# A change to a kernel

A Trainium2 kernel in raw Bass. Each change is traced through the code before it is run; then its result is given, and at the end why.

## The inputs

From the reference program:

~~~python
kernel_name = 'mk_adj_resnorm_d4_adj_256_80f1c6'
~~~

The reference program's inputs, by name, type and shape:

~~~text
x: float32 [128, 64, 256]
adj: float32 [64, 64]
L0_gnn_Wc: float32 [256, 256]
L0_gnn_bc: float32 [256]
L0_gnn_g1: float32 [256]
L0_gnn_be1: float32 [256]
L0_gnn_Wq: float32 [256, 256]
L0_gnn_Wk: float32 [256, 256]
L0_gnn_Wv: float32 [256, 256]
L0_gnn_Wo: float32 [256, 256]
L0_gnn_bo: float32 [256]
L0_gnn_g2: float32 [256]
L0_gnn_be2: float32 [256]
L0_gnn_W1: float32 [256, 512]
L0_gnn_b1: float32 [512]
L0_gnn_W2: float32 [512, 256]
L0_gnn_b2: float32 [256]
L0_gnn_g3: float32 [256]
L0_gnn_be3: float32 [256]
L1_gnn_Wg0: float32 [256, 256]
L1_gnn_bg0: float32 [256]
L1_gnn_Wg1: float32 [256, 256]
L1_gnn_bg1: float32 [256]
L1_gnn_Wih: float32 [4, 1024, 256]
L1_gnn_Whh: float32 [4, 1024, 256]
L1_gnn_bih: float32 [4, 1024]
L1_gnn_bhh: float32 [4, 1024]
L2_gnn_W1: float32 [512, 256]
L2_gnn_b1: float32 [512]
L2_gnn_g1: float32 [512]
L2_gnn_be1: float32 [512]
L2_gnn_W2: float32 [256, 512]
L2_gnn_b2: float32 [256]
L2_gnn_g2: float32 [256]
L2_gnn_be2: float32 [256]
L3_gnn_Wq: float32 [256, 128]
L3_gnn_bq: float32 [128]
L3_gnn_Wk: float32 [256, 128]
L3_gnn_bk: float32 [128]
L3_gnn_Wv: float32 [256, 128]
L3_gnn_bv: float32 [128]
L3_gnn_Wo: float32 [128, 256]
L3_gnn_bo: float32 [256]
L3_gnn_alpha: float32 []
L3_gnn_gamma: float32 []
~~~

## The kernel

This version passes the check below. Parts that the changes do not touch are left out, as marked.

~~~python
from contextlib import ExitStack
import concourse.bass as bass
from concourse import mybir
ALU = mybir.AluOpType
ACT = mybir.ActivationFunctionType
F32 = mybir.dt.float32
F32R = mybir.dt.float32r
AX_X = mybir.AxisListType.X
P = 128
BATCH, NODES, D = 128, 64, 256
TOKENS = BATCH * NODES
KD = D // P
# ... lines 13 to 19 left out
EPS = 1e-5
# ... lines 21 to 24 left out
GROUP = 256
STREAMS = 4
TILES = GROUP // P
TURNS = TOKENS // GROUP // STREAMS
# ... lines 29 to 36 left out
class Chain:
    def __init__(self, eng, sem, per_turn=0):
        self.eng, self.sem, self.per_turn = eng, sem, per_turn
        self.base, self.n = 0, 0
    def turn(self, i):
        assert self.n in (0, self.per_turn), (self.n, self.per_turn)
        self.base, self.n = i * self.per_turn, 0
    def at(self, i, n):
        self.base, self.n = i * self.per_turn, n
    def step(self, ins):
        ins.then_inc(self.sem, 1)
        self.n += 1
    def settle(self):
        self.eng.wait_ge(self.sem, self.base + self.n)
    def end(self):
        assert self.n == self.per_turn, (self.n, self.per_turn)
# ... lines 53 to 72 left out
def build_program(nc, ctx, t, out_rows):
    def sb(name, shape):
        return ctx.enter_context(nc.sbuf_tensor(name, shape, F32))
    def sem(name):
        return ctx.enter_context(nc.semaphore(name))
    phase_sems = []
    def psem(name):
        phase_sems.append(nc.alloc_semaphore(name))
        return phase_sems[-1]
    def sems(name, n=STREAMS):
        return [psem(f"{name}{s}") for s in range(n)]
    def end_phase():
        nc.clear_and_free_semaphores(list(phase_sems))
        phase_sems.clear()
        nc.all_engine_barrier()
    H = sb("H", [P, KD, BATCH, NODES])
    Hflat = H[:].rearrange("p k b n -> p k (b n)")
# ... lines 90 to 106 left out
    MB = HID2 // P
    bn1_col = sb("bn1_col", [P, 3, MB])
    bn2_col = sb("bn2_col", [P, 3, KD])
# ... lines 110 to 113 left out
    bn1_ss = sb("bn1_ss", [P, 2, MB])
    bn2_ss = sb("bn2_ss", [P, 2, KD])
    minus_half = sb("minus_half", [P, 16])
    eps_tile = sb("eps_tile", [P, TILES])
    bn_mv = sb("bn_mv", [P, MB, 2])
    bn_tmp = sb("bn_tmp", [P, 3, MB])
# ... lines 120 to 126 left out
    NJ = 2 * TILES
# ... lines 128 to 132 left out
    H2 = upper.enter_context(nc.sbuf_tensor("H2", [P, KD, BATCH, NODES], F32))
# ... lines 134 to 212 left out
    def rows_of_group(view, s, turn):
        return view[bass.ds(turn * STREAMS + s, 1)].rearrange("g p t d -> (g p) t d")
    def columns_of(state, s, turn):
        return state[:, :, bass.ds((turn * STREAMS + s) * GROUP, GROUP)]
    x_rows, out_view = group_rows(t["x"]), group_rows(out_rows)
    state0, state1 = (group_rows(v) for v in state_rows)
    S = range(STREAMS)
    def raw(v):
        return v.bitcast(F32)
    PASSES = ((0, 0), (1, 0), (0, 1))
    def exact_mm(pe, out, lhsT, rhs, start, stop):
        for n, (a, b) in enumerate(PASSES):
# ... lines 225 to 234 stand in the diff
        return t[name].partition_broadcast(P)
    LN_STATS = 2 * TILES - 1
    def ln_statistics(dve, c, y, s, ready):
        for n in range(TILES):
            c.step(dve.bn_stats(ln_stats[:, s, n, :], y[:, n, :]))
        c.settle()
        alone(dve, waits_passed)
        for n in range(TILES):
            ins = dve.bn_aggr(ln_mv[:, s, n, :], ln_stats[:, s, n, :])
            if n < TILES - 1:
                c.step(ins)
        ins.then_inc(ready, 1)
    def ln_reciprocal(pool, c, s, ready, rstd, count):
        pool.wait_ge(ready, count)
        c.step(pool.tensor_tensor(ln_veps[:, s, :], ln_mv[:, s, :, 1], eps_tile[:, 0:TILES], ALU.add))
        c.settle()
        pool.tensor_tensor(ln_rstd[:, s, :], ln_veps[:, s, :], minus_half[:, 0:TILES], ALU.pow).then_inc(rstd, 1)
    LN_SHIFT = 3
    def ln_reciprocal_and_shift(pool, c, s, ready, rstd, count):
        pool.wait_ge(ready, count)
        c.step(pool.tensor_tensor(ln_veps[:, s, :], ln_mv[:, s, :, 1], eps_tile[:, 0:TILES], ALU.add))
        c.step(pool.tensor_tensor(ln_shift[:, s, :], zeros[:], ln_mv[:, s, :, 0], ALU.subtract))
        c.settle()
        c.step(pool.tensor_tensor(ln_rstd[:, s, :], ln_veps[:, s, :], minus_half[:, 0:TILES], ALU.pow))
        c.settle()
        pool.tensor_tensor(ln_shift[:, s, :], ln_shift[:, s, :], ln_rstd[:, s, :], ALU.mult).then_inc(rstd, 1)
    def ln_apply(act, y, s, rstd, count):
        act.wait_ge(rstd, count)
        for n in range(TILES):
            ins = act.activation(y[:, n, :], y[:, n, :], ACT.Identity, bias=ln_shift[:, s, n:n + 1],
                                 scale=ln_rstd[:, s, n:n + 1])
        return ins
    LN_AFFINE = 2 * TILES
    def ln_affine(dve, c, y, s, g, be, ready, rstd, count, ready_count=None):
        dve.wait_ge(ready, count if ready_count is None else ready_count)
# ... lines 270 to 274 left out
        for n in range(TILES):
            ins = dve.scalar_tensor_tensor(out=y[:, n, :], in0=y[:, n, :], scalar=ln_rstd[:, s, n:n + 1], in1=be,
# ... lines 277 to 280 left out
    class Steps:
        def __init__(self, eng, name, per_slot):
            self.per_slot = per_slot
            total = sum(per_slot.values())
            self.chains = [Chain(eng, x, total) for x in sems(name)]
        def enter(self, s, slot, turn):
            c = self.chains[s]
            c.at(turn, sum(n for k, n in self.per_slot.items() if k < slot))
            return c
# ... lines 290 to 309 left out
    zeroed = psem("zeroed")
    small_steps = psem("small_steps")
    small_mm = psem("small_mm")
    pool_made = psem("pool_made")
    s_loaded = psem("s_loaded")
    adj_loaded = psem("adj_loaded")
    scal_loaded = psem("scal_loaded")
    deg_ready = psem("deg_ready")
    sq_ready = psem("sq_ready")
    tr_ready = psem("tr_ready")
    p_ready = psem("p_ready")
    squared = psem("squared")
    q_ready = psem("q_ready")
    w0_hi = psem("w0_hi")
    w0_split = psem("w0_split")
    pool_steps, sums_asked, spread_asked = psem("pool_steps"), psem("sums_asked"), psem("spread_asked")
    spread_done = psem("spread_done")
    refine_made = psem("refine_made")
    tables_made, lnorm_ready, late_made = psem("tables_made"), psem("lnorm_ready"), psem("late_made")
# ... lines 329 to 353 left out
    (xr0_loaded, mixed, mixed_ready, product_done, turned, fm_hi, fm_ready,
     var_ready, rstd_ready, x_ready, biased_ready, qkv_done, qkv_ready, sc_done, sc_ready, exp_ready, at_ready,
     atT_ready, up_done, gelu_ready, var2_ready, rstd2_ready, y_made, yx_ready, y_ready, y_stored) = (sems(n) for n in
# ... lines 357 to 368 left out
        sp={2: 56, 4: 68, 18: 122})
    with nc.Block() as block:
        @block.sync
        def _(sp):
# ... lines 373 to 382 left out
            sp.dma_start(tiles_of(xs[0]), rows_of_group(x_rows, 0, 0)).then_inc(xs_loaded[0], 16)
            for dst, name in ((Wc, "Wc"), (Wq, "Wq"), (Wk, "Wk"), (Wv, "Wv"), (Wo, "Wo"), (W1, "W1"), (W2, "W2")):
                sp.dma_start(dst, t[name]).then_inc(w0_loaded, 16)
            for dst, name in ((bc, "bc"), (g1, "g1"), (be1, "be1"), (bo, "bo"), (g2, "g2"), (be2, "be2"),
                              (b2, "b2"), (g3, "g3"), (be3, "be3")):
                sp.dma_start(dst, rows(name)).then_inc(w0_loaded, 16)
            for s in range(1, STREAMS):
                sp.dma_start(tiles_of(xs[s]), rows_of_group(x_rows, s, 0)).then_inc(xs_loaded[s], 16)
            for dst, name in ((lstm_b2[:, 0], "lstm_bih"), (lstm_b2[:, 1], "lstm_bhh"), (b1_col[:], "b1"),
                              (bn1_col[:], "bn1"), (bn2_col[:], "bn2"), (qk3_bias[:], "qk3b"), (col[:, 8:10], "bg0")):
                sp.dma_start(dst, t[name]).then_inc(small_loaded, 16)
            sp.dma_start(bv3_col[:], t["bv3"]).then_inc(small_loaded, 16)
# ... lines 395 to 398 left out
            def stage(s, slot, turn):
                if slot == 2 and not (isinstance(turn, int) and turn == TURNS - 1):
                    sp.wait_ge(x_ready[s], 2 * turn + 1)
                    sp.dma_start(xs_t[s], rows_of_group(x_rows, s, turn + 1)).then_inc(xs_loaded[s], 16)
# ... lines 403 to 415 left out
        def _(pool):
# ... lines 417 to 469 left out
            steps = Steps(pool, "l0_pool", {1: 1, 11: 1})
            tail = Steps(pool, "l0_pool_tail", {15: 1, 17: LN_SHIFT})
# ... lines 472 to 496 left out
        def _(act):
# ... lines 498 to 501 left out
            def stage(s, slot, turn):
# ... lines 503 to 515 left out
                if slot == 7:
                    act.wait_ge(sc_ready[s], turn + 1)
                    for j in range(2 * NJ):
                        ins = act.activation(attn[s][:, j, :], score_blocks(s)[:, j // NJ, j % NJ, :], ACT.Exp,
                                             bias=sm_max[:, s, j:j + 1])
# ... lines 521 to 531 left out
                if slot == 14:
                    act.wait_ge(up_done[s], turn + 1)
                    for m in range(HID0 // P):
                        ins = act.activation(mT[s][:, m, :], up_ps(s)[:, m, :], ACT.Gelu, bias=b1_col[:, m:m + 1])
# ... lines 536 to 540 left out
        def _(dve):
# ... lines 542 to 608 left out
            steps = Steps(dve, "l0_dve", {1: 1 + LN_STATS, 2: LN_AFFINE, 8: 2, 11: 1 + LN_STATS,
                                          12: LN_AFFINE - 1})
            tail = Steps(dve, "l0_dve_tail", {15: 1 + LN_STATS, 16: LN_AFFINE - 1, 17: LN_STATS})
# ... lines 612 to 806 left out
    with nc.Block() as block:
        @block.sync
        def _(sp):
            for s in ORDER:
                sp.dma_start(xg_t[s], rows_of_group(state0, s, 0)).then_inc(xg_loaded[s], 16)
            sp.dma_start(wstage[1], t["whh"][1]).then_inc(stage_loaded[1], 16)
            with sp.Fori(0, TURNS - 1) as turn:
                for s in ORDER:
                    sp.wait_ge(ga_done[s], turn + 1)
                    sp.dma_start(xg_t[s], rows_of_group(state0, s, turn + 1)).then_inc(xg_loaded[s], 16)
        @block.scalar
        def _(act):
            act.wait_ge(gcn_loaded, 3 * 16)
            act.activation(wg_r[:, 0], gcn_raw, ACT.Copy).then_inc(wg_hi, 1)
            ahead(act, gcn_ready)
            with act.Fori(0, TURNS) as turn:
                for s in ORDER:
                    act.wait_ge(ga_done[s], turn + 1)
                    act.activation(graph_order(zg[s][:, 0]), mixed_by_graph(s), ACT.Copy).then_inc(zg_hi[s], 1)
                for s in ORDER:
                    act.wait_ge(tg_ready[s], KD * turn + KD)
                    act.activation(h1[s][:, 0], tg_f[s], ACT.Relu).then_inc(h1_hi[s], 1)
                for s in ORDER:
                    act.wait_ge(gb_done[s], turn + 1)
                    for k in range(KD):
                        ins = act.activation(columns_of(Hflat, s, turn)[:, k, :].rearrange("p (n g i) -> p g n i",
                                                                                           n=TILES, g=2),
                                             mixed_by_graph(s)[:, :, TILES * k:TILES * k + TILES, :], ACT.Relu)
                    ins.then_inc(gcn_ready[s], 1)
# ... lines 836 to 901 left out
    LS = 2
# ... lines 903 to 909 left out
    for _ in range(LS):
# ... lines 911 to 924 left out
    l2w2_r = wslot[L2_SLOTS[1]].rearrange("p h (m n) -> p h m n", m=MB)
# ... lines 926 to 931 left out
    class Step:
# ... lines 933 to 945 left out
        def part(self, v):
            return v[:, :, 0:self.cols]
# ... lines 948 to 964 left out
    for n, after in enumerate((FIRST_OF[1] + 2, FIRST_OF[1] + 6, FIRST_OF[2] + 2, FIRST_OF[3], FIRST_OF[3] + 4,
                               FIRST_OF[4], FIRST_OF[4] + 4), 1):
        for k in range(KD):
            SPLIT_AFTER.setdefault(after, []).append((n, k))
    (gates_done, act_done, ig_ready, cell_ready, tanh_ready, hid_ready, x_hi, x_ready, dve_steps) = (
        sems("lstm_" + n, LS) for n in ("gates", "act", "ig", "cell", "tanh", "hid", "xhi", "xr", "dve"))
    w_hi, w_ready = psem("w_hi"), psem("w_ready")
    with nc.Block() as block:
        @block.sync
        def _(sp):
            for dst, name in ((Wq3, "Wq3"), (Wk3, "Wk3"), (Wv3, "Wv3"), (Wo3, "Wo3")):
                sp.dma_start(dst, t[name]).then_inc(l3_loaded, 16)
            sp.dma_start(bo3, rows("bo3")).then_inc(l3_loaded, 16)
            for n, (name, p, _) in enumerate(MATRICES):
                if n >= 2:
                    sp.wait_ge(w_ready, KD * (n - 1))
                    sp.dma_start(wstage[n % 2], t[name][p]).then_inc(stage_loaded[n % 2], 16)
            sp.wait_ge(w_ready, KD * (L2_WEIGHTS - 1))
            for k, name in enumerate(("L2W1", "L2W2")):
                halves = t[name].rearrange("p a b -> p (a b)")
                sp.dma_start(wstage[L2_WEIGHTS % 2][:, k, :], halves).then_inc(stage_loaded[L2_WEIGHTS % 2], 16)
        @block.scalar
        def _(act):
            def split_weights(n, k):
                act.wait_ge(stage_loaded[n % 2], 16 * (n // 2 + 1) + (16 if n == L2_WEIGHTS else 0))
                act.activation(wslot[slots_of(n)[k]][:, 0, :], wstage[n % 2][:, k, :], ACT.Copy).then_inc(w_hi, 1)
            def split_x(x):
# ... lines 992 to 994 left out
                act.activation(x.as_window(xin[x.s][:, 0]), x.window(), ACT.Copy).then_inc(x_hi[x.s], 1)
# ... lines 996 to 999 left out
            for n, x in enumerate(steps_l):
# ... lines 1001 to 1003 left out
                if x.nth:
                    act.wait_ge(hid_ready[s], x.nth)
                for a, q in enumerate(x.gates):
                    if q == SIGM_F:
                        act.wait_ge(ig_ready[s], sum(1 for y in steps_l[:n + 1] if y.s == s and y.j))
                    if q == SIGM_O:
                        act.wait_ge(cell_ready[s], x.nth + 1)
                        act.activation(x.part(bg), x.part(cell[s]), ACT.Tanh).then_inc(tanh_ready[s], 1)
                    act.wait_ge(gates_done[s], gb + a + 1)
                    for m in range(KD):
                        ins = act.activation(into[q][:, m, 0:x.cols], gate_ps(q, m, x.cols),
                                             ACT.Tanh if q == TANH_G else ACT.Sigmoid,
                                             bias=lstm_bias[:, x.p - 1, 2 * q + m:2 * q + m + 1])
                    ins.then_inc(act_done[s], 1)
# ... lines 1018 to 1022 left out
        def _(dve):
# ... lines 1024 to 1028 left out
            def split_x(x):
                dve.wait_ge(x_hi[x.s], x.nth + 1)
                dve.tensor_tensor(x.as_window(xin[x.s][:, 1]), x.window(), x.as_window(raw(xin[x.s][:, 0])),
                                  ALU.subtract).then_inc(x_ready[x.s], 1)
# ... lines 1033 to 1036 left out
            chains = [Chain(dve, dve_steps[s]) for s in range(LS)]
            for n, x in enumerate(steps_l):
# ... lines 1039 to 1042 left out
                if x.j == 0:
                    dve.tensor_tensor(cl, bi, bg, ALU.mult).then_inc(cell_ready[s], 1)
                else:
                    dve.tensor_tensor(bi, bi, bg, ALU.mult).then_inc(ig_ready[s], 1)
# ... lines 1047 to 1051 left out
                dve.wait_ge(tanh_ready[s], x.nth + 1)
# ... lines 1053 to 1068 left out
        def _(pe):
            for n, x in enumerate(steps_l):
                s, before = x.s, steps_l[n - 1] if n else None
                pe.wait_ge(w_ready, READY["whh" if x.j else "wih", x.p - 1])
                pe.wait_ge(x_ready[s], x.nth + 1)
                if x.j:
                    pe.wait_ge(hid_ready[s], x.nth)
                operands = [("wih", xin, k) for k in range(KD)] + [("whh", hin, k) for k in range(KD) if x.j]
                for q in x.gates:
                    if before and q in before.gates:
                        pe.wait_ge(act_done[before.s], before.gates_before + before.gates.index(q) + 1)
                    for m in range(KD):
                        f = slice((q * KD + m) * P, (q * KD + m + 1) * P)
                        for a, (name, src, k) in enumerate(operands):
                            w = wslot[SLOTS[name, x.p - 1][k]]
                            mm = exact_mm(pe, gate_ps(q, m, x.cols), lambda h: w[:, h, f],
                                          lambda h: src[s][:, h, k, 0:x.cols], a == 0, a == len(operands) - 1)
                    mm.then_inc(gates_done[s], 1)
    end_phase()
    upper.close()
    upper = ctx.enter_context(ExitStack())
    H2 = upper.enter_context(nc.sbuf_tensor("H2_state", [P, KD, BATCH, NODES], F32))
    H2flat = H2[:].rearrange("p k b n -> p k (b n)")
    H2_words = H2[:].rearrange("p k b n -> p (k b n)")
    cb = region(arena[:, W3_WORDS:])
# ... lines 1094 to 1107 stand in the diff
        act={0: 0, 2: 17, 3: 26, 4: 42},
# ... lines 1109 to 1136 stand in the diff
            for s in S:
                sp.dma_start(ys_t[s], rows_of_group(state0, s, 0)).then_inc(ys_loaded[s], 16)
            def stage(s, slot, turn):
                if slot == 3:
                    sp.wait_ge(l1_ready[s], turn + 1)
                    sp.dma_start(rows_of_group(state1, s, turn), ys_t[s]).then_inc(l1_stored[s], 16)
                if slot == 5 and not (isinstance(turn, int) and turn == TURNS - 1):
                    sp.wait_ge(l1_stored[s], 16 * turn + 16)
                    alone(sp, waits_passed)
# ... lines 1146 to 1156 stand in the diff
            weave(pool, TURNS, plan2, "pool", stage)
            pool.wait_ge(bn1_var, 1)
            pool.tensor_tensor(bn_tmp[:, 2, 0:MB], bn_tmp[:, 1, 0:MB], minus_half[:, 0:MB], ALU.pow)\
                .then_inc(bn1_pow, 1)
        @block.scalar
        def _(act):
            ahead(act, h2_kept, by=2)
            def stage(s, slot, turn):
                if slot == 0:
                    act.wait_ge(h_turned[s], turn + 1)
                    act.activation(hs_f[s], columns_of(Hflat, s, turn), ACT.Copy).then_inc(hs_ready[s], 1)
                if slot == 2:
                    ln_apply(act, ys_t[s], s, l1_rstd[s], turn + 1).then_inc(l1_ready[s], 1)
                if slot == 3:
                    act.wait_ge(g2_done[s], turn + 1)
                    act.activation(graph_order(ag[s][:, 0]), mixed_by_graph(s), ACT.Copy).then_inc(ag_hi[s], 1)
                if slot == 4:
                    act.wait_ge(up2_done[s], turn + 1)
                    alone(act, waits_passed)
                    act.activation(columns_of(Hflat, s, turn), feature_major(s, 0), ACT.Copy).then_inc(h2_kept[s], 1)
                    act.activation(columns_of(H2flat, s, turn), feature_major(s, 1), ACT.Copy)\
                       .then_inc(h2_kept[s], 1)
            weave(act, TURNS, plan2, "act", stage)
# ... lines 1180 to 1185 stand in the diff
                    dve.wait_ge(h_turned[s], turn + 2)
                    dve.wait_ge(ys_loaded[s], 16 * turn + 16)
                    c.step(dve.tensor_tensor(ys_t[s], token_major(s, 0), ys_t[s], ALU.add))
                    c.settle()
                    ln_statistics(dve, c, ys_t[s], s, l1_var[s])
                if slot == 3:
                    dve.wait_ge(ag_hi[s], turn + 1)
                    dve.tensor_tensor(graph_order(ag[s][:, 1]), mixed_by_graph(s), graph_order(raw(ag[s][:, 0])),
# ... lines 1194 to 1199 stand in the diff
                            dve.bn_stats(bn_stats1[:, KD * h + m, bass.ds((turn * STREAMS + s) * 6, 6)],
                                         columns_of(state, s, turn)[:, m, :]).then_inc(st_taken[s], 1)
# ... lines 1202 to 1208 stand in the diff
            def stage(s, slot, turn):
                if slot == 1:
                    pe.wait_ge(hs_ready[s], turn + 1)
                    pe.wait_ge(h2_kept[s], 2 * turn + 2)
                    for n in range(TILES):
# ... lines 1214 to 1220 left out
                if slot == 4:
                    pe.wait_ge(ag_ready[s], turn + 1)
                    for m in range(MB):
                        for k in range(KD):
                            mm = exact_mm(pe, feature_major(s, m // KD)[:, m % KD, :],
# ... lines 1226 to 1228 left out
            weave(pe, TURNS, plan2, "pe", stage)
    end_phase()
    eb = region(arena[:, W3_WORDS:])
    WIDE = 2 * GROUP
    WIDES = TOKENS // WIDE
# ... lines 1234 to 1245 stand in the diff
        b = KD * (g % (8 // KD))
# ... lines 1247 to 1326 stand in the diff
    v3 = [db(TILES, ATT3) for _ in S]
    bd3 = [db(TILES, P) for _ in S]
    atT3 = [db(TILES, P) for _ in S]
    hs3 = [db(KD, GROUP) for _ in S]
    rf_t = [tiles_of(v.rearrange("p a n -> p (a n)")) for v in qk3]
    x3_t, x3b_t, xr_t, y3_t = ([tiles_of(v) for v in b] for b in (x3, x3b, xr, xT3))
    xT3_f = [blocks_of(v) for v in xT3]
    (xr_loaded, hn_ready, h9_turned, var9, rstd9, x3_ready, x3b_ready, x3_turned, xT3_ready, qk3_done, qk3_ready,
     v3_done, v3_ready, sc3_done, sc3_ready, exp3_ready, at3_ready, at3_turned, atT3_ready, o3_done, o3T_ready,
     wo3_done, rf_ready, child_done, y3_ready, stored) = (sems("l3_" + n) for n in
                                                          ("xr", "hn", "ht", "var", "rstd", "x3", "x3b", "xt",
# ... lines 1338 to 1344 stand in the diff
        act={0: 8, 2: 27, 3: 29, 4: 34, 5: 38, 7: 38, 9: 43, 10: 45, 13: 57},
        dve={1: 23, 6: 35, 8: 42, 11: 47, 12: 51},
        pool={1: 23, 3: 28, 12: 51},
        sp={10: 33, 13: 57})
    with nc.Block() as block:
# ... lines 1350 to 1360 stand in the diff
                    sp.dma_start(rows_of_group(out_view, s, turn), y3_t[s]).then_inc(stored[s], 16)
            weave(sp, TURNS, plan4, "sp", stage)
            for s in S:
# ... lines 1364 to 1382 stand in the diff
                    for m in range(KD):
                        ins = act.activation(hs3[s][:, m, :], columns_of(Hflat, s, turn)[:, m, :],
# ... lines 1385 to 1391 stand in the diff
                    act.activation(xT3_f[s], feature_major(s, 1), ACT.Copy).then_inc(xT3_ready[s], 1)
                if slot == 4:
                    act.wait_ge(qk3_done[s], turn + 1)
                    for m in range(2):
                        ins = act.activation(qk3[s][:, m, :], feature_major(s, 0)[:, m, :], ACT.Identity,
                                             bias=qk3_bias[:, m:m + 1], scale=1.0 if m else float(ATT3) ** -0.5)
                    ins.then_inc(qk3_ready[s], 1)
                if slot == 5:
                    act.wait_ge(v3_done[s], turn + 1)
                    act.activation(v3[s], token_major(s, 1, ATT3), ACT.Copy).then_inc(v3_ready[s], 1)
                if slot == 7:
                    act.wait_ge(sc3_ready[s], turn + 1)
                    for n in range(TILES):
                        ins = act.activation(bd3[s][:, n, :], token_major(s, 0, P)[:, n, :], ACT.Exp,
                                             bias=sm_max[:, s, n:n + 1])
                    ins.then_inc(exp3_ready[s], 1)
                if slot == 9:
                    act.wait_ge(at3_turned[s], turn + 1)
                    act.activation(atT3[s], token_major(s, 0, P), ACT.Copy).then_inc(atT3_ready[s], 1)
                if slot == 10:
                    act.wait_ge(o3_done[s], turn + 1)
# ... lines 1413 to 1422 stand in the diff
            def stage(s, slot, turn):
                c = (steps if slot < 12 else tail).enter(s, slot, turn)
                if slot == 1:
                    dve.wait_ge(h9_turned[s], turn + 2)
                    dve.wait_ge(xr_loaded[s], 16 * turn + 16)
                    c.step(dve.tensor_tensor(x3_t[s], token_major(s, 0), xr_t[s], ALU.add))
                    c.settle()
                    ln_statistics(dve, c, x3_t[s], s, var9[s])
# ... lines 1431 to 1434 left out
                if slot == 8:
                    dve.wait_ge(exp3_ready[s], turn + 1)
                    c.step(dve.tensor_reduce(sm_sum[:, s, 0:TILES], bd3[s], AX_X, ALU.add))
                    c.settle()
                    c.step(dve.reciprocal(sm_inv[:, s, 0:TILES], sm_sum[:, s, 0:TILES]))
                    c.settle()
                    dve.tensor_tensor(bd3[s], bd3[s], sm_inv[:, s, 0:TILES].unsqueeze(2).to_broadcast([P, TILES, P]),
                                      ALU.mult).then_inc(at3_ready[s], 1)
                if slot == 11:
                    dve.wait_ge(wo3_done[s], turn + 1)
                    dve.wait_ge(x3b_ready[s], turn + 1)
                    dve.tensor_tensor(rf_t[s], token_major(s, 0), x3b_t[s], ALU.add).then_inc(rf_ready[s], 1)
                if slot == 12:
# ... lines 1448 to 1458 stand in the diff
                if slot == 1:
                    pe.wait_ge(hn_ready[s], turn + 1)
                    pe.wait_ge(rf_ready[s], turn + 1)
                    for n in range(TILES):
# ... lines 1463 to 1466 left out
                if slot == 3:
                    pe.wait_ge(x3_ready[s], turn + 1)
                    for n in range(TILES):
                        for k in range(KD):
                            mm = pe.transpose(feature_major(s, 1)[:, k, n * P:(n + 1) * P],
                                              x3_t[s][:, n, k * P:(k + 1) * P], ident[:])
# ... lines 1473 to 1559 left out
~~~

## The check

Each version is built for the chip and then run in the instruction-level simulator with its race detector on. The run must end, and the outputs must be finite and agree with the reference within bounds. A version can fail by a data race, a semaphore race, a deadlock, NaN or inf, wrong values, a read of memory that it has not written, or a refusal by the build. The simulator fills memory that was never written with NaN and refuses most reads of bytes that still belong to an earlier tile.

## Change 1, to the kernel above

~~~diff
--- before.py
+++ after.py
@@ -225,10 +225,10 @@
             mm = pe.matmul(out, lhsT(a), rhs(b), start=start and n == 0, stop=stop and n == len(PASSES) - 1)
         return mm
     waits_passed = sem("waits_passed")
-    small_loaded = sem("small_loaded")
-    w0_loaded = sem("w0_loaded")
+    small_loaded = psem("small_loaded")
+    w0_loaded = psem("w0_loaded")
     gcn_loaded = sem("gcn_loaded")
-    xs_loaded = [sem(f"xs_loaded{s}") for s in range(STREAMS)]
+    xs_loaded = sems("xs_loaded")
     stage_loaded = [sem(f"stage_loaded{n}") for n in range(2)]
     l3_loaded = sem("l3_loaded")
     def rows(name):
@@ -1094,14 +1094,17 @@
     hs, ys = ([cb(G2) for _ in S] for _ in range(2))
     hs_f = [blocks_of(v) for v in hs]
     ys_t = [tiles_of(v) for v in ys]
-    bn_stats1 = cb(MB, STREAMS * TURNS * 6)
+    BN1_WORDS = STREAMS * TURNS * 6
+    BN1_EARLY = STREAMS * (TURNS - 1) * 6
+    EARLY_TOKENS = float((TURNS - 1) * STREAMS * GROUP)
+    bn_stats1 = cb(MB, BN1_WORDS + 3)
     cr = region(R[:, 0:4 * 2 * GATES * D])
     ag = [cr(2, KD, GROUP) for _ in S]
     (hs_ready, ys_loaded, h_turned, l1_var, l1_rstd, l1_ready, l1_stored, g2_done, ag_hi, ag_ready, up2_done,
      h2_kept, st_taken) = (sems(n) for n in
                            ("hs_ready", "ys_loaded", "h_turned", "l1_var", "l1_rstd", "l1_ready", "l1_stored",
                             "g2_done", "ag_hi", "ag_ready", "up2_done", "h2_kept", "st_taken"))
-    bn1_var, bn1_pow, bn_steps = (psem(n) for n in ("bn1_var", "bn1_pow", "bn_steps"))
+    bn1_var, bn1_pow, bn_steps, bn1_count = (psem(n) for n in ("bn1_var", "bn1_pow", "bn_steps", "bn1_count"))
     plan2 = dict(
         period=48, lead=(0, 13, 21, 30),
         pe={1: 1, 3: 21, 4: 35},
@@ -1109,28 +1112,28 @@
         dve={1: 3, 3: 26, 5: 47},
         pool={1: 7},
         sp={3: 24, 5: 36})
-    def fold_batch_norm(dve, c, stats, cols, ss, blocks, ready, made, biased):
+    def early_statistics(dve, c, stats, early, words, m):
+        c.step(dve.bn_aggr(bn_mv[:, m, :], stats[:, m, 0:early]))
+        c.settle()
+        c.step(dve.tensor_copy(stats[:, m, words + 1:words + 2], bn_mv[:, m, 0:1]))
+        c.step(dve.tensor_scalar(stats[:, m, words + 2:words + 3], bn_mv[:, m, 1:2], EARLY_TOKENS, None, ALU.mult))
+    def fold_batch_norm(dve, c, stats, early, cols, ss, blocks, ready, made):
+        c.settle()
         for m in range(blocks):
-            c.step(dve.bn_aggr(bn_mv[:, m, :], stats[:, m, :]))
+            c.step(dve.bn_aggr(bn_mv[:, m, :], stats[:, m, early:]))
         c.settle()
         mv = bn_mv[:, 0:blocks, :]
-        if biased:
-            c.step(dve.tensor_scalar(bn_tmp[:, 0, 0:blocks], mv[:, :, 0], -1.0, None, ALU.mult))
-        else:
-            c.step(dve.tensor_tensor(bn_tmp[:, 0, 0:blocks], mv[:, :, 0], cols[:, 0, :], ALU.add))
-        c.step(dve.tensor_scalar(bn_tmp[:, 1, 0:blocks], mv[:, :, 1], EPS, None, ALU.add))
+        dve.tensor_scalar(bn_tmp[:, 1, 0:blocks], mv[:, :, 1], EPS, None, ALU.add).then_inc(ready, 1)
+        c.step(dve.tensor_tensor(bn_tmp[:, 0, 0:blocks], mv[:, :, 0], cols[:, 0, :], ALU.add))
         c.settle()
-        dve.sem_inc(ready, 1)
-        if not biased:
-            c.step(dve.tensor_tensor(bn_tmp[:, 0, 0:blocks], cols[:, 0, :], bn_tmp[:, 0, 0:blocks], ALU.subtract))
-            c.settle()
+        c.step(dve.tensor_tensor(bn_tmp[:, 0, 0:blocks], cols[:, 0, :], bn_tmp[:, 0, 0:blocks], ALU.subtract))
+        c.settle()
         dve.wait_ge(made, 1)
         c.step(dve.tensor_tensor(ss[:, 0, :], bn_tmp[:, 2, 0:blocks], cols[:, 1, :], ALU.mult))
         c.settle()
         c.step(dve.tensor_tensor(bn_tmp[:, 0, 0:blocks], bn_tmp[:, 0, 0:blocks], ss[:, 0, :], ALU.mult))
         c.settle()
-        c.step(dve.tensor_tensor(ss[:, 1, :], bn_tmp[:, 0, 0:blocks], cols[:, 2, :], ALU.add))
-        c.settle()
+        return dve.tensor_tensor(ss[:, 1, :], bn_tmp[:, 0, 0:blocks], cols[:, 2, :], ALU.add)
     with nc.Block() as block:
         @block.sync
         def _(sp):
@@ -1146,11 +1149,10 @@
                     sp.wait_ge(g2_done[s], turn + 1)
                     sp.dma_start(ys_t[s], rows_of_group(state0, s, turn + 1)).then_inc(ys_loaded[s], 16)
             weave(sp, TURNS, plan2, "sp", stage)
-            for s in S:
-                sp.wait_ge(l1_stored[s], 16 * TURNS)
         @block.gpsimd
         def _(pool):
             steps = Steps(pool, "p7_pool", {1: LN_SHIFT})
+            pool.memset(bn_stats1[:, :, BN1_WORDS:BN1_WORDS + 1], EARLY_TOKENS).then_inc(bn1_count, 1)
             def stage(s, slot, turn):
                 if slot == 1:
                     ln_reciprocal_and_shift(pool, steps.enter(s, slot, turn), s, l1_var[s], l1_rstd[s], turn + 1)
@@ -1180,6 +1182,7 @@
         @block.vector
         def _(dve):
             steps = Steps(dve, "p7_dve", {1: 1 + LN_STATS})
+            early = Chain(dve, bn_steps)
             def stage(s, slot, turn):
                 c = steps.enter(s, slot, turn)
                 if slot == 1:
@@ -1194,6 +1197,11 @@
                                       ALU.subtract)\
                        .then_inc(ag_ready[s], 1)
                 if slot == 5:
+                    if isinstance(turn, int) and turn == TURNS - 1:
+                        if s == STREAMS - 1:
+                            for x in S:
+                                dve.wait_ge(st_taken[x], MB * (TURNS - 1))
+                        early_statistics(dve, early, bn_stats1, BN1_EARLY, BN1_WORDS, STREAMS - 1 - s)
                     for h, state in enumerate((Hflat, H2flat)):
                         dve.wait_ge(h2_kept[s], 2 * turn + h + 3)
                         for m in range(KD):
@@ -1202,7 +1210,9 @@
             weave(dve, TURNS, plan2, "dve", stage)
             for s in S:
                 dve.wait_ge(st_taken[s], MB * TURNS)
-            fold_batch_norm(dve, Chain(dve, bn_steps), bn_stats1, bn1_col, bn1_ss, MB, bn1_var, bn1_pow, False)
+            dve.wait_ge(bn1_count, 1)
+            early.step(fold_batch_norm(dve, early, bn_stats1, BN1_EARLY, bn1_col, bn1_ss, MB, bn1_var, bn1_pow))
+            early.settle()
         @block.tensor
         def _(pe):
             ahead(pe, h_turned)
@@ -1234,12 +1244,15 @@
     BUFS = 2
     KH = MB // 2
     rf32 = [eb(MB, WIDE) for _ in range(BUFS)]
-    bn_stats2 = eb(KD, WIDES * 6)
+    BN2_WORDS = WIDES * 6
+    BN2_EARLY = (WIDES - BUFS) * 6
+    bn_stats2 = eb(KD, BN2_WORDS + 3)
     er = region(R[:, 0:4 * 2 * GATES * D])
     rr = [er(2, MB, WIDE) for _ in range(BUFS)]
-    relu_half, split_half, read_half, out2_ready, st2_taken, split_steps = (
+    relu_part, split_part, read_half, out2_part, st2_taken, split_steps = (
         sems("wide_" + n, BUFS) for n in ("relu", "split", "read", "out", "stats", "steps"))
-    bn2_var, bn2_pow, bn_steps2 = psem("bn2_var"), psem("bn2_pow"), psem("bn_steps2")
+    bn2_var, bn2_pow, bn_steps2, bn2_done = psem("bn2_var"), psem("bn2_pow"), psem("bn_steps2"), psem("bn2_done")
+    last_read, bn2_count = psem("last_read"), psem("bn2_count")
     def wide_cols(state, g):
         return state[:, :, g * WIDE:(g + 1) * WIDE]
     def wide_out(g):
@@ -1247,80 +1260,6 @@
         return ps[:, b:b + KD, :]
     def nth(g):
         return g // BUFS
-    with nc.Block() as block:
-        @block.gpsimd
-        def _(pool):
-            pool.wait_ge(bn2_var, 1)
-            pool.tensor_tensor(bn_tmp[:, 2, 0:KD], bn_tmp[:, 1, 0:KD], minus_half[:, 0:KD], ALU.pow)\
-                .then_inc(bn2_pow, 1)
-        @block.scalar
-        def _(act):
-            def relu(g):
-                b = g % BUFS
-                for h in range(2):
-                    if nth(g):
-                        act.wait_ge(split_half[b], 2 * nth(g) - 1 + h)
-                    for m in range(KH * h, KH * h + KH):
-                        state = (Hflat, H2flat)[m // KD]
-                        ins = act.activation(rf32[b][:, m, :], wide_cols(state, g)[:, m % KD, :], ACT.Relu,
-                                             bias=bn1_ss[:, 1, m:m + 1], scale=bn1_ss[:, 0, m:m + 1])
-                    ins.then_inc(relu_half[b], 1)
-            def evict(g):
-                b = g % BUFS
-                act.wait_ge(relu_half[b], 2 * nth(g) + 2)
-                act.wait_ge(read_half[b], 2 * nth(g) + 2)
-                act.activation(wide_cols(Hflat, g), wide_out(g), ACT.Copy).then_inc(out2_ready[b], 1)
-            for g in range(BUFS):
-                relu(g)
-            for g in range(WIDES):
-                if g + BUFS < WIDES:
-                    relu(g + BUFS)
-                evict(g)
-        @block.vector
-        def _(dve):
-            chains = [Chain(dve, split_steps[b]) for b in range(BUFS)]
-            def split(g):
-                b = g % BUFS
-                c = chains[b]
-                for h in range(2):
-                    k = slice(KH * h, KH * h + KH)
-                    dve.wait_ge(relu_half[b], 2 * nth(g) + h + 1)
-                    if nth(g):
-                        dve.wait_ge(read_half[b], 2 * nth(g) - 1 + h)
-                    c.step(dve.tensor_scalar(rr[b][:, 0, k, :], rf32[b][:, k, :], 1.0, None, ALU.mult))
-                    c.settle()
-                    dve.tensor_tensor(rr[b][:, 1, k, :], rf32[b][:, k, :], raw(rr[b][:, 0, k, :]), ALU.subtract)\
-                       .then_inc(split_half[b], 1)
-            def stats(g):
-                b = g % BUFS
-                dve.wait_ge(out2_ready[b], nth(g) + 1)
-                for m in range(KD):
-                    dve.bn_stats(bn_stats2[:, m, 6 * g:6 * g + 6],
-                                 wide_cols(Hflat, g)[:, m, :]).then_inc(st2_taken[b], 1)
-            for g in range(BUFS):
-                split(g)
-            for g in range(WIDES):
-                if g + BUFS < WIDES:
-                    split(g + BUFS)
-                stats(g)
-            for b in range(BUFS):
-                dve.wait_ge(st2_taken[b], KD * WIDES // BUFS)
-            fold_batch_norm(dve, Chain(dve, bn_steps2), bn_stats2, bn2_col, bn2_ss, KD, bn2_var, bn2_pow, False)
-        @block.tensor
-        def _(pe):
-            for g in range(WIDES):
-                b = g % BUFS
-                if g >= 8 // KD:
-                    pe.wait_ge(out2_ready[b], nth(g - 8 // KD) + 1)
-                for h in range(2):
-                    pe.wait_ge(split_half[b], 2 * nth(g) + h + 1)
-                    for m in range(KD):
-                        for k in range(KH * h, KH * h + KH):
-                            mm = exact_mm(pe, wide_out(g)[:, m, :],
-                                          lambda q: l2w2_r[:, q, k, m * P:(m + 1) * P],
-                                          lambda q: rr[b][:, q, k, :], k == 0, k == MB - 1)
-                    mm.then_inc(read_half[b], 1)
-    end_phase()
     db = region(H2_words)
     x3, xT3, x3b, xr = ([db(G2) for _ in S] for _ in range(4))
     qk3 = [db(2, GROUP) for _ in S]
@@ -1338,7 +1277,6 @@
                                                            "xT", "qkd", "qkr", "vd", "vr", "scd", "scr", "exr",
                                                            "atr", "att", "atT", "od", "oT", "wod", "rfr", "chd",
                                                            "y3", "stored"))
-    var9b, rstd9b = sems("l3_var_b"), sems("l3_rstd_b")
     plan4 = dict(
         period=34, lead=(0, 8, 17, 26),
         pe={1: 19, 3: 28, 4: 30, 5: 32, 6: 35, 9: 42, 10: 44, 11: 46, 12: 48},
@@ -1350,11 +1288,13 @@
         @block.sync
         def _(sp):
             ahead(sp, stored, by=16)
+            for b in range(BUFS):
+                sp.wait_ge(relu_part[b], MB * WIDES // BUFS)
             for s in S:
                 sp.dma_start(xr_t[s], rows_of_group(state1, s, 0)).then_inc(xr_loaded[s], 16)
             def stage(s, slot, turn):
                 if slot == 10 and not (isinstance(turn, int) and turn == TURNS - 1):
-                    sp.wait_ge(var9[s], turn + 1)
+                    sp.wait_ge(var9[s], 2 * turn + 1)
                     sp.dma_start(xr_t[s], rows_of_group(state1, s, turn + 1)).then_inc(xr_loaded[s], 16)
                 if slot == 13:
                     sp.wait_ge(y3_ready[s], turn + 1)
@@ -1364,19 +1304,51 @@
                 sp.wait_ge(stored[s], 16 * TURNS + 16)
         @block.gpsimd
         def _(pool):
+            pool.memset(bn_stats2[:, :, BN2_WORDS:BN2_WORDS + 1], EARLY_TOKENS).then_inc(bn2_count, 1)
+            pool.wait_ge(bn2_var, 1)
+            pool.tensor_tensor(bn_tmp[:, 2, 0:KD], bn_tmp[:, 1, 0:KD], minus_half[:, 0:KD], ALU.pow)\
+                .then_inc(bn2_pow, 1)
             steps, tail = Steps(pool, "p9_pool", {1: LN_SHIFT}), Steps(pool, "p9_pool_tail", {12: LN_SHIFT})
             def stage(s, slot, turn):
                 if slot == 1:
-                    ln_reciprocal_and_shift(pool, steps.enter(s, slot, turn), s, var9[s], rstd9[s], turn + 1)
+                    ln_reciprocal_and_shift(pool, steps.enter(s, slot, turn), s, var9[s], rstd9[s], 2 * turn + 1)
                 if slot == 12:
-                    ln_reciprocal_and_shift(pool, tail.enter(s, slot, turn), STREAMS + s, var9b[s], rstd9b[s],
-                                            turn + 1)
+                    ln_reciprocal_and_shift(pool, tail.enter(s, slot, turn), STREAMS + s, var9[s], rstd9[s],
+                                            2 * turn + 2)
                 if slot == 3:
                     pool.wait_ge(x3_ready[s], turn + 1)
                     pool.tensor_tensor(x3b_t[s], x3_t[s], over_tiles(bo3), ALU.add).then_inc(x3b_ready[s], 1)
             weave(pool, TURNS, plan4, "pool", stage)
         @block.scalar
         def _(act):
+            def relu(g):
+                b = g % BUFS
+                for h in range(2):
+                    if nth(g):
+                        act.wait_ge(split_part[b], MB * (nth(g) - 1) + KH * h + KH)
+                    for m in range(KH * h, KH * h + KH):
+                        state = (Hflat, H2flat)[m // KD]
+                        act.activation(rf32[b][:, m, :], wide_cols(state, g)[:, m % KD, :], ACT.Relu,
+                                             bias=bn1_ss[:, 1, m:m + 1], scale=bn1_ss[:, 0, m:m + 1])\
+                           .then_inc(relu_part[b], 1)
+            def evict(g):
+                b = g % BUFS
+                act.wait_ge(relu_part[b], MB * nth(g) + MB)
+                if g == WIDES - 1:
+                    act.wait_ge(last_read, 1)
+                    act.activation(wide_cols(Hflat, g)[:, 0, :], wide_out(g)[:, 0, :], ACT.Copy).then_inc(out2_part[b], 1)
+                    act.wait_ge(read_half[b], 2 * nth(g) + 2)
+                    act.activation(wide_cols(Hflat, g)[:, 1, :], wide_out(g)[:, 1, :], ACT.Copy).then_inc(out2_part[b], 1)
+                else:
+                    act.wait_ge(read_half[b], 2 * nth(g) + 2)
+                    act.activation(wide_cols(Hflat, g), wide_out(g), ACT.Copy).then_inc(out2_part[b], KD)
+            for g in range(BUFS):
+                relu(g)
+            for g in range(WIDES):
+                if g + BUFS < WIDES:
+                    relu(g + BUFS)
+                evict(g)
+            act.wait_ge(bn2_done, 1)
             def stage(s, slot, turn):
                 if slot == 0:
                     act.wait_ge(h9_turned[s], turn + 1)
@@ -1385,7 +1357,7 @@
                                              ACT.Identity, bias=bn2_ss[:, 1, m:m + 1], scale=bn2_ss[:, 0, m:m + 1])
                     ins.then_inc(hn_ready[s], 1)
                 if slot == 2:
-                    ln_apply(act, x3_t[s], s, rstd9[s], turn + 1).then_inc(x3_ready[s], 1)
+                    ln_apply(act, x3_t[s], s, rstd9[s], 2 * turn + 1).then_inc(x3_ready[s], 1)
                 if slot == 3:
                     act.wait_ge(x3_turned[s], turn + 1)
                     act.wait_ge(stored[s], 16 * turn + 16)
@@ -1413,10 +1385,47 @@
                     act.activation(atT3[s], token_major(s, 1, P), ACT.Identity, bias=bv3_col[:, 0:1])\
                        .then_inc(o3T_ready[s], 1)
                 if slot == 13:
-                    ln_apply(act, y3_t[s], STREAMS + s, rstd9b[s], turn + 1).then_inc(y3_ready[s], 1)
+                    ln_apply(act, y3_t[s], STREAMS + s, rstd9[s], 2 * turn + 2).then_inc(y3_ready[s], 1)
             weave(act, TURNS, plan4, "act", stage)
         @block.vector
         def _(dve):
+            chains = [Chain(dve, split_steps[b]) for b in range(BUFS)]
+            def split(g):
+                b = g % BUFS
+                c = chains[b]
+                pieces = range(MB) if g == 0 else range(0, MB, KH)
+                for first_k in pieces:
+                    k = slice(first_k, first_k + (1 if g == 0 else KH))
+                    dve.wait_ge(relu_part[b], MB * nth(g) + k.stop)
+                    if nth(g):
+                        dve.wait_ge(read_half[b], 2 * nth(g) - 1 + first_k // KH)
+                    c.step(dve.tensor_scalar(rr[b][:, 0, k, :], rf32[b][:, k, :], 1.0, None, ALU.mult))
+                    c.settle()
+                    dve.tensor_tensor(rr[b][:, 1, k, :], rf32[b][:, k, :], raw(rr[b][:, 0, k, :]), ALU.subtract)\
+                       .then_inc(split_part[b], k.stop - first_k)
+            def stats(g):
+                b = g % BUFS
+                for m in range(KD):
+                    dve.wait_ge(out2_part[b], KD * nth(g) + (m + 1 if g == WIDES - 1 else KD))
+                    dve.bn_stats(bn_stats2[:, m, 6 * g:6 * g + 6],
+                                 wide_cols(Hflat, g)[:, m, :]).then_inc(st2_taken[b], 1)
+            early2 = Chain(dve, bn_steps2)
+            for g in range(BUFS):
+                split(g)
+            for g in range(WIDES):
+                if g + BUFS < WIDES:
+                    split(g + BUFS)
+                if g == WIDES - BUFS:
+                    for b in range(BUFS):
+                        dve.wait_ge(st2_taken[b], KD * (WIDES - BUFS) // BUFS)
+                    for m in range(KD):
+                        early_statistics(dve, early2, bn_stats2, BN2_EARLY, BN2_WORDS, m)
+                stats(g)
+            for b in range(BUFS):
+                dve.wait_ge(st2_taken[b], KD * WIDES // BUFS)
+            dve.wait_ge(bn2_count, 1)
+            fold_batch_norm(dve, early2, bn_stats2, BN2_EARLY, bn2_col, bn2_ss, KD, bn2_var, bn2_pow)\
+                .then_inc(bn2_done, 1)
             steps = Steps(dve, "p9_dve", {1: 1 + LN_STATS, 8: 2})
             tail = Steps(dve, "p9_dve_tail", {12: 1 + LN_STATS})
             ahead(dve, rf_ready)
@@ -1448,11 +1457,33 @@
                     dve.wait_ge(child_done[s], turn + 1)
                     c.step(dve.tensor_tensor(y3_t[s], token_major(s, 1), x3_t[s], ALU.add))
                     c.settle()
-                    ln_statistics(dve, c, y3_t[s], STREAMS + s, var9b[s])
+                    ln_statistics(dve, c, y3_t[s], STREAMS + s, var9[s])
                 (steps if slot < 12 else tail).leave(s, slot)
             weave(dve, TURNS, plan4, "dve", stage)
         @block.tensor
         def _(pe):
+            for g in range(WIDES):
+                b = g % BUFS
+                if g >= 8 // KD:
+                    pe.wait_ge(out2_part[b], KD * nth(g - 8 // KD) + KD)
+                def part(m, k):
+                    return exact_mm(pe, wide_out(g)[:, m, :],
+                                    lambda q: l2w2_r[:, q, k, m * P:(m + 1) * P],
+                                    lambda q: rr[b][:, q, k, :], k == 0, k == MB - 1)
+                for h in range(2):
+                    if g == 0:
+                        for k in range(KH * h, KH * h + KH):
+                            pe.wait_ge(split_part[b], k + 1)
+                            for m in range(KD):
+                                mm = part(m, k)
+                    else:
+                        pe.wait_ge(split_part[b], MB * nth(g) + KH * h + KH)
+                        for m in range(KD):
+                            for k in range(KH * h, KH * h + KH):
+                                mm = part(m, k)
+                            if g == WIDES - 1 and h == 1 and m == 0:
+                                mm.then_inc(last_read, 1)
+                    mm.then_inc(read_half[b], 1)
             pe.wait_ge(l3_loaded, 5 * 16)
             ahead(pe, h9_turned)
             def stage(s, slot, turn):
~~~

### Trace

1. The diff in order.
 - Hunk 1: `small_loaded`, `w0_loaded` and `xs_loaded` become phase semaphores.
 - Hunk 2: `bn_stats1` grows by 3 words per block, and `bn1_count` is added.
 - Hunk 3: `early_statistics` is new. `fold_batch_norm` is rewritten, puts `ready` on an instruction, and returns its last instruction without an increment.
 - Hunk 4: in the plan2 block, the sync engine loses its closing waits on `l1_stored`. Pool gains a memset of the count word.
 - Hunks 5 to 7: vector computes early statistics in slot 5 of the last turn, then folds.
 - Hunk 8: `bn_stats2` grows, and the wide semaphores are renamed and counted in parts. `bn2_done`, `last_read` and `bn2_count` are new.
 - Hunk 9: the separate wide block and its `end_phase()` go.
 - Remaining hunks: the wide work moves into the plan4 block, and `var9b`/`rstd9b` merge into `var9`/`rstd9`.

2. Constants: TOKENS = 8192, GROUP = 256, STREAMS = 4, TURNS = 8, KD = 2. From `(Hflat, H2flat)[m // KD]`, MB = 4, so KH = 2. WIDE = 512, WIDES = 16, BUFS = 2. EARLY_TOKENS = 7·4·256 = 7168. For the second norm the early part is 14·512 = 7168, the same number, so sharing the constant is right. The growth is 12 words and 6 words per partition, which is small.

3. Does the merged aggregate have the right form? `bn_stats1` early covers words 0:168, the late groups are 168:192, and word 192 is the count, 193 the mean, 194 variance times 7168. The late slice has 27 words, nine triples. The second has early 0:84, late 84:96 plus 3, which makes 15 words, five triples. Aggregating triples of count, mean and scaled variance gives the same totals. The Trainium skill does not state a layout for this instruction, but the formula agrees with triples.

4. Is the early aggregate ordered after the statistics it reads? `if s == STREAMS - 1` holds the four waits for 4·7 = 28, and the block taken is `STREAMS - 1 - s`. If stream 3 is met first in the last turn, block 0 comes first and the waits precede everything. If stream 0 is met first, blocks 3, 2 and 1 are read without them. How `weave` applies `lead=(0, 13, 21, 30)` is left out. The paired reversal of index and condition points to stream 3 first. This stays a possible fault, not a shown one.

5. Fold. `c.settle()` closes the early copy and scale. Then come four aggregates and a settle. `bn_tmp[:, 1]` is written with `.then_inc(ready, 1)`, and Pool reads it after `wait_ge(bn1_var, 1)`. `bn_tmp[:, 2]` is read after `wait_ge(made, 1)`. The returned instruction is stepped and settled for norm 1 and raises `bn2_done` for norm 2. The count word is covered by `dve.wait_ge(bn1_count, 1)` and `dve.wait_ge(bn2_count, 1)`.

6. The removed waits: `for s in S: sp.wait_ge(l1_stored[s], 16 * TURNS)`. Which wait takes over? The store is in sync slot 3: `sp.dma_start(rows_of_group(state1, s, turn), ys_t[s]).then_inc(l1_stored[s], 16)`. The other wait is in slot 5, under `not (isinstance(turn, int) and turn == TURNS - 1)`.
 - Turn 0: the store raises to 16, and slot 5 waits for 16.
 - Turn 3: the wait is for 64.
 - Turn 6: the store raises to 112, and slot 5 waits for 16·6 + 16 = 112.
 - Turn 7: the store raises to 128, and slot 5 is skipped. Nothing waits for 128.

7. Could another engine wait on it? The printed scalar, vector and Pool stages wait on `h_turned`, `l1_rstd`, `g2_done`, `up2_done`, `ys_loaded`, `ag_hi`, `h2_kept`, `st_taken`. None names `l1_stored`. The left-out tensor lines cannot be checked here. In the plan4 block the name never appears, and could not, since it is freed.

8. What follows the block? `end_phase()` runs `nc.clear_and_free_semaphores(list(phase_sems))`, and `l1_stored` comes from `sems`, so it is in that list. Four stores of turn 7 each still owe increments up to 128. An engine barrier holds engines. The Trainium skill says a DMA's data has landed only once the full semaphore increment has arrived, and that issuing engines merely start transfers on the shared DMA engines. So the clear is not ordered with those increments, and an increment landing late would reach a cleared or reused semaphore.

9. Does the data follow? `xr_t` reads `state1` in the plan4 block, with turn 7 rows read later. No wait on `l1_stored` covers the stores of those rows. `rf32` in `region(arena[:, W3_WORDS:])` takes the same start as `hs`, `ys`, so relu can overwrite bytes a store still reads. Both come after the clear.

10. The merged block otherwise. `xr_t` lies in H2 words. Sync waits for `relu_part[b]` at 4·16/2 = 32, and each buffer gets 8 groups times 4, so relu has finished reading H2. Scalar's H2 writes follow `bn2_done`. Pool's first write to `x3b_t` waits on `x3_ready`, and vector's to `x3_t` waits on `xr_loaded`.

11. Wide counts. `split_part[b]` rises by 4 per group: four single pieces for g = 0, else 2 + 2. Relu of g = 2 waits for 4·0 + 2 and 4·0 + 4; g = 14 waits for 26 and 28. Evict of g = 15 takes column block 0 after `last_read`, while the tensor engine writes block 1 in another bank. `out2_part` reaches 16 per buffer, and the tensor wait at g = 4 is 2·0 + 2. These agree.

12. Merged `var9`: slot 1 of turn t makes 2t+1 and slot 12 makes 2t+2. Vector places slot 12 at 51 and the next turn's slot 1 at 34 + 23 = 57, so the order holds.

13. Hunk 1: the waits on `small_loaded` and `w0_loaded` are in left-out lines, so their last counts before the first clear cannot be checked here.

14. Weighing. The missing wait for 128 on `l1_stored` is certain on every schedule, and the first thing it meets is the clear in `end_phase()`. The unordered `ys` accesses come after. The early-statistics order and the hidden waits are only possible. The forecast is an unordered semaphore clear, with a data race as the near alternative.

Verdict before the run: it fails with a semaphore race (chance of passing: 14 in 100).

### Result

The version failed with a semaphore race.

~~~text
SemaphoreRace: Pool (I-12526) clears semaphore 129:l1_stored0 from 128 to 0 but is not ordered after these increments of it, which may then land after it:
  SP (I-11434) (incremented it to 128)
~~~

## Trying a fix

Steps 6 to 8 found this: SP's I-11434 is the turn 7 store that takes `l1_stored0` to 128, and Pool's I-12526 is the clear in `end_phase()`. The deleted SP loop must return for all streams. No other printed DMA semaphore lost its last wait.

~~~diff
--- before.py
+++ after.py
@@ -1150,4 +1150,6 @@
                     sp.dma_start(ys_t[s], rows_of_group(state0, s, turn + 1)).then_inc(ys_loaded[s], 16)
             weave(sp, TURNS, plan2, "sp", stage)
+            for s in S:
+                sp.wait_ge(l1_stored[s], 16 * TURNS)
         @block.gpsimd
         def _(pool):
~~~

Each stream makes eight stores of 16, so the count of 128 is reached and the wait can end. SP then closes the block after every store, which orders the clear, the later `state1` loads and the reuse of the `ys` bytes. The wait adds no space and no new count. What remains is a second fault hidden behind the clear: the merged wide block in the last phase, never reached in order by this run. Chance of passing: 83 in 100.

The patched version passed the check.

The run confirms that the clear is ordered and that no second fault shows in the simulator; the patched version was not run on a chip. It cures the fault by restoring a deleted wait, and adds no more order than the clear needs. It gives up only the overlap of the last four stores with the phase end. The merged wide block and the early statistics stay, though no run tested either alone.

## Why change 1 failed

The rule of the case comes from the message: a clear must be ordered after every earlier increment. The four waits for 128 at the end of the sync engine's program in the plan2 block ordered the clear after the turn 7 stores before the change.

On a chip nothing guarantees the order, but the stores are issued well before the vector engine finishes its last statistics and fold. Whether an increment would in fact land late is not run and unclear.

The trace in hindsight. Steps 6 to 8 decided it, and they hold. The recounts hold too: 7168 early tokens for both norms, nine and five triples, 32 for `relu_part`, 26 and 28 for g = 14. Step 7's list of waits omits `l1_var`, on which the Pool stage waits through `ln_reciprocal_and_shift`; that is not `l1_stored`, so its conclusion stands. Step 7 rested partly on left-out tensor lines; the message confirms its conclusion. Step 9's overlap of `rf32` with `ys` rests on the printed region start, with the size `G2` left out; its race was not reported, and the patched version lacks it, since its waits order those stores. The doubts of step 4 about stream order and step 13 about the `small_loaded` and `w0_loaded` waits are closed for the simulator by the patched version, which keeps both pieces of code.

To carry over. When a wait at the end of a phase is dropped, compare the highest value still waited for with the value after the last increment, especially where the in-loop wait skips the last turn and the phase end clears the semaphore.
